# Group norm, 3x3 convolution and nearest-code lookup, each added to the residual

A Trainium2 kernel in raw Bass, and a series of changes to it. Each change is traced through the code, then its result is given.

The kernel streams 16 images through `ring`, an SBUF buffer of 38 slots, each holding a pair of 512-pixel halves; `walk` gives every compute engine the same sequence of pairs. For each pair the scalar engine normalises pixels and splits them into fp16 high parts, Pool and the vector engine build row transforms and low parts, and the tensor engine runs the convolution segments into `ps_m` and the code scores into `ps_score`. The vector engine picks the best code, the sync engine spreads the indices over all partitions, and a one-hot matmul into `ps_code` fetches the code vector. In the tail pairs 256 to 274 no convolution segment remains: the scalar engine scales `ps_code` into `m1` with `scale_codes`, and Pool adds `m1` to the pixels with `add_codes`. Counting semaphores such as `code_done`, `code_scaled` and `out_done` order every hand-over between engines.

## The inputs

The reference program's inputs, by name, type and shape:

~~~text
x: float32 [16, 128, 128, 128]
L0_conv_weight: float32 [128, 128, 3, 3]
L1_conv_embedding: float32 [512, 128]
~~~

## The kernel

This version passes the check below.

~~~python
from contextlib import ExitStack
import numpy as np
import concourse.bass as bass
from concourse import mybir
F32 = mybir.dt.float32
F16 = mybir.dt.float16
I32 = mybir.dt.int32
U32 = mybir.dt.uint32
ALU = mybir.AluOpType
ACT = mybir.ActivationFunctionType
AX = mybir.AxisListType
P = 128
IMGS, H, W = 16, 128, 128
CODES = 512
BLOCKS = CODES // P
TAPS = 9
SEGS = 4
KW = 3
PROW = 2
COUPLES = 2 * PROW
ROWS = 4
CH = ROWS * W
TILES = CH // P
CPI = H // ROWS
PPI = CPI // 2
PAIRS = IMGS * PPI
HALO = 2
GROUP = 4
EPS = 1e-5
L_STAT = PPI + 1
L_LOAD = L_STAT + 1
L_VQZ = PPI + 1
L_VQ = L_VQZ + 1
L_OUT = L_VQ + 1
RING = L_LOAD + L_VQ + 2
ZS = 64.0
WS = 256.0
C_ID, C_GRP, C_CODE = 0, P, 2 * P
C_ALL = 2 * P + BLOCKS
def constants():
    c = np.zeros((P, C_ALL), np.float32)
    c[:, C_ID:C_ID + P] = np.eye(P)
    c[:, C_GRP:C_GRP + P] = np.kron(np.eye(P // GROUP), np.full((GROUP, GROUP), 1.0 / GROUP))
    c[:, C_CODE:C_CODE + BLOCKS] = np.arange(P)[:, None] + P * np.arange(BLOCKS)[None, :]
    return c
def walk(eng, pair):
    def span(lo, hi, on):
        with eng.Fori(lo, hi) as t:
            pair(t, on)
    front = {"stats1", "no_vq"}
    convz = front | {"convz"}
    conv = convz | {"conv", "end"}
    full = conv - {"no_vq"} | {"vqz", "vq", "idx0", "idx1", "out0", "out1"}
    pair(-L_STAT, front)
    with eng.Fori(1, L_STAT - 2) as i:
        pair(i - L_STAT, front)
    pair(-2, front, gn=(1, 0))
    pair(-1, convz, first=0)
    pair(0, conv - {"end"})
    pair(1, conv)
    span(2, PPI - 2, conv)
    pair(PPI - 2, conv, gn=(1, 1))
    pair(PPI - 1, conv, first=1)
    pair(PPI, conv)
    pair(PPI + 1, conv | {"vqz"}, gn=(2, 0))
    pair(PPI + 2, conv - {"no_vq"} | {"vqz", "vq", "idx1"})
    pair(PPI + 3, full)
    span(PPI + 4, 2 * PPI - 2, full)
    with eng.Fori(1, IMGS - 2) as j:
        pair(PPI * j + PPI - 2, full, gn=(1, j + 1))
        pair(PPI * j + PPI - 1, full, first=j + 1)
        pair(PPI * j + PPI, full)
        pair(PPI * j + PPI + 1, full, gn=(2, j))
        with eng.Fori(PPI * j + PPI + 2, PPI * j + 2 * PPI - 2) as t:
            pair(t, full)
    late = full - {"stats1"}
    last = PAIRS - PPI
    pair(last - 2, full, gn=(1, IMGS - 1))
    pair(last - 1, late, first=IMGS - 1)
    pair(last, late)
    pair(last + 1, late, gn=(2, IMGS - 2))
    span(last + 2, PAIRS - 1, late)
    pair(PAIRS - 1, late - {"convz"})
    tail = {"no_conv", "vqz", "vq", "idx0", "idx1", "out0", "out1"}
    pair(PAIRS, tail | {"end"})
    pair(PAIRS + 1, tail, gn=(2, IMGS - 1))
    span(PAIRS + 2, PAIRS + L_VQZ, tail)
    pair(PAIRS + L_VQZ, tail - {"vqz"})
    pair(PAIRS + L_VQ, {"no_conv", "idx0", "out0", "out1"})
def program(nc, x, weight, embedding, const, out, idx_line):
    ctx = ExitStack()
    with ctx:
        def sb(name, shape, dt=F32):
            return ctx.enter_context(nc.sbuf_tensor(name, shape, dt))
        def pb(name, shape, dt=F32):
            return ctx.enter_context(nc.psum_tensor(name, shape, dt))
        def sem(name):
            return ctx.enter_context(nc.semaphore(name))
        ring = sb("ring", [P, RING, COUPLES, 2, W])
        cst = sb("cst", [P, C_ALL])
        id16 = sb("id16", [P, P], F16)
        wT = sb("wT", [P, 2, SEGS * KW, P], F16)
        eT = sb("eT", [P, 2, CODES], F16)
        eR = sb("eR", [P, 2, BLOCKS, P], F16)
        code_bias = sb("code_bias", [P, CODES])
        zb = sb("zb", [P, 2 * COUPLES + HALO, W + HALO])
        t32 = [sb(f"t32{k}", [P, COUPLES, W + HALO]) for k in range(2)]
        th = sb("th", [P, 2, SEGS, COUPLES, W + HALO], F16)
        m1 = sb("m1", [P, COUPLES, W])
        junk = sb("junk", [P, 2 * CH], mybir.dt.bfloat16)
        z32v = sb("z32v", [P, CH])
        zv = [sb(f"zv{h}", [P, 2, CH], F16) for h in range(2)]
        scores = [sb(f"scores{q}", [P, CODES]) for q in range(TILES)]
        best = [sb(f"best{q}", [P, 8]) for q in range(TILES)]
        place = [sb(f"place{h}", [P, TILES, 8], U32) for h in range(2)]
        idx16 = [sb(f"idx16{h}", [P, TILES], F16) for h in range(2)]
        idx_row = [sb(f"idx_row{h}", [P, CH], F16) for h in range(2)]
        onehot = sb("onehot", [P, BLOCKS, CH], F16)
        stat = [None, sb("stat1", [P, 2, PPI, 1]), sb("stat2", [P, 2, PPI, 1])]
        neg_shift = [None, sb("neg_shift1", [P, 1]), sb("neg_shift2", [P, 1])]
        next_shift = sb("next_shift", [P, 1])
        gn_ab = [None, sb("gn_ab1", [P, 2]), sb("gn_ab2", [P, 2])]
        gt = sb("gt", [P, 16])
        small = sb("small", [P, 16])
        conv_scale = small[:, 0:1]
        code_scale = small[:, 1:2]
        neg_conv_scale = small[:, 3:4]
        def scratch(slot, shape):
            n = int(np.prod(shape))
            names = "abc"[:len(shape)]
            flat = ring[:, slot:slot + 2].rearrange("p s c e w -> p (s c e w)")[:, 0:n]
            return flat.rearrange(f"p ({' '.join(names)}) -> p {' '.join(names)}",
                                  **{k: v for k, v in zip(names[1:], shape[1:])})
        S0 = L_LOAD + 1
        w_nat = scratch(S0, [P, TAPS])
        w_scaled = scratch(S0 + 2, [TAPS, P])
        w_hi = scratch(S0 + 4, [SEGS * KW, P // 2]).bitcast(F16)
        w_lo = scratch(S0 + 6, [SEGS * KW, P // 2]).bitcast(F16)
        w_seg = scratch(S0 + 16, [SEGS * KW, P])
        e_nat = scratch(S0 + 8, [BLOCKS, P])
        e_sc = scratch(S0 + 10, [BLOCKS, P])
        diag = scratch(S0 + 12, [BLOCKS, P])
        ones = scratch(S0 + 14, [P])
        ps_m = [pb(f"ps_m{s}", [P, CH]) for s in range(SEGS)]
        ps_score = [pb(f"ps_score{k}", [P, CODES]) for k in range(2)]
        ps_gn = pb("ps_gn", [P, CH])
        ps_code = pb("ps_code", [P, CH])
        ps_t16 = [ps[:, 0:P // 2].bitcast(F16) for ps in (ps_gn, ps_code)]
        loaded = [sem(f"loaded{h}") for h in range(2)]
        stored = [sem(f"stored{h}") for h in range(2)]
        stat_done = [None, sem("stat1_done"), sem("stat2_done")]
        zb_done = sem("zb_done")
        t32_done = sem("t32_done")
        thi_done = sem("thi_done")
        th_done = sem("th_done")
        seg_done = sem("seg_done")
        m1_done = sem("m1_done")
        xm_done = sem("xm_done")
        x1_done = sem("x1_done")
        shift_done = sem("shift_done")
        z32v_done = sem("z32v_done")
        zhv_done = sem("zhv_done")
        zv_done = sem("zv_done")
        score_done = sem("score_done")
        best_done = sem("best_done")
        place_done = sem("place_done")
        idx_done = sem("idx_done")
        idx_saved = sem("idx_saved")
        row_done = sem("row_done")
        onehot_done = sem("onehot_done")
        code_done = sem("code_done")
        code_scaled = sem("code_scaled")
        out_done = sem("out_done")
        gn_dve = sem("gn_dve")
        gn_pe = sem("gn_pe")
        gn_act = sem("gn_act")
        gn_ready = [None, sem("gn_ready1"), sem("gn_ready2")]
        in_const, in_w, in_e = sem("in_const"), sem("in_w"), sem("in_e")
        su_dve = sem("su_dve")
        su_pe = sem("su_pe")
        su_pool = sem("su_pool")
        GN_DVE = 13
        GN_MEANS, GN_DIST, GN_VAR = 4, 7, 8
        NO_CONV = 2 * (PAIRS - L_VQ) - 2
        xv = x.rearrange("b c (k h r) w -> c b k h (r w)", h=2, r=ROWS)
        ov = out.rearrange("b c (k h r) w -> c b k h (r w)", h=2, r=ROWS)
        def pixels(pair):
            return ring[:, pair % RING, :, :, :].rearrange("p c e w -> p (c e w)")
        def slot(pair, h):
            return pixels(pair)[:, h * CH:(h + 1) * CH]
        def rows(pair, e):
            return ring[:, pair % RING, :, e, :]
        d = [zb[:, 2 * (i // 2):2 * (i // 2) + 2 * COUPLES, :].rearrange(
            "p (k e) w -> p k e w", e=2)[:, :, i % 2, :] for i in range(4)]
        seg_input = [(d[1], d[2], ALU.add), (d[2], d[1], ALU.subtract),
                     (d[0], d[2], ALU.subtract), (d[1], d[3], ALU.subtract)]
        def couples(ps):
            return ps[:, :].rearrange("p (k w) -> p k w", w=W)
        code_pixels = ps_code[:, :].rearrange("p (w r) -> p r w", r=TILES)
        def gn_turn(k, m):
            if isinstance(m, int) and (k, m) in ((1, 0), (2, IMGS - 1)):
                return 0 if k == 1 else 2 * m + 1
            return 2 * m - 1 if k == 1 else 2 * m + 2
        def gn_half(gn):
            return None if gn is None else 2 - gn[0]
        def hold(eng, s, value):
            if not isinstance(value, int):
                value = eng.to_reg(value)
                eng.wait_ge(in_const, 16)
            eng.wait_ge(s, value)
        def lo(eng, t, s):
            hold(eng, thi_done, SEGS * (t + 1) + s + 1)
            eng.tensor_tensor(th[:, 1, s, :, :], t32[s % 2][:, :, :], th[:, 0, s, :, :],
                              ALU.subtract).then_inc(th_done, 1)
        def add_m1(eng, t, e):
            hold(eng, m1_done, t + 1)
            eng.tensor_tensor(rows(t, e), rows(t, e), m1[:, :, :], ALU.add).then_inc(xm_done, 1)
        block = ctx.enter_context(nc.Block())
        @block.sync
        def _(sp):
            sp.dma_start(cst[:, :], const).then_inc(in_const, 16)
            sp.dma_start(w_nat.rearrange("p a b -> p (a b)"),
                         weight.rearrange("o c i j -> o (c i j)")).then_inc(in_w, 16)
            sp.dma_start(e_nat, embedding.rearrange("(b k) c -> k b c", k=P)).then_inc(in_e, 16)
            def load(p, h):
                if not (isinstance(p, int) and p == 0):
                    sp.wait_ge(loaded[h], 16 * p)
                sp.dma_start(slot(p, h), xv[:, p // PPI, p % PPI, h, :]).then_inc(loaded[h], 16)
            def store(p, h):
                values = 2 * p + h + 1, 16 * p
                if not isinstance(p, int):
                    values = [sp.to_reg(n) for n in values]
                sp.wait_ge(out_done, values[0])
                if not (isinstance(p, int) and p == 0):
                    sp.wait_ge(stored[h], values[1])
                sp.dma_start(ov[:, p // PPI, p % PPI, h, :], slot(p, h)).then_inc(stored[h], 16)
            def spread(w, h):
                values = 16 * w, w + 1, 16 * (w + 1), w - 1
                if not isinstance(w, int):
                    values = [sp.to_reg(n) for n in values]
                if not (isinstance(w, int) and w < 1):
                    sp.wait_ge(row_done, values[0])
                sp.wait_ge(idx_done, values[1])
                sp.dma_start(idx_line.rearrange("(p r) -> p r", r=TILES),
                             idx16[1 - h][:, :]).then_inc(idx_saved, 16)
                if not (isinstance(w, int) and w < 2):
                    sp.wait_ge(onehot_done, values[3])
                sp.wait_ge(idx_saved, values[2])
                sp.dma_start(idx_row[1 - h][:, :], idx_line.partition_broadcast(P)).then_inc(row_done, 16)
            for p in range(L_LOAD - L_STAT):
                for h in range(2):
                    load(p, h)
            def pair(t, on, first=None, gn=None):
                for h in range(2):
                    if "stats1" in on and not (isinstance(t, int) and t + L_LOAD >= PAIRS):
                        if "reuse" in on:
                            sp.wait_ge(stored[h], 16 * (t + L_LOAD - RING + 1))
                        load(t + L_LOAD, h)
                    if f"idx{h}" in on:
                        spread(2 * (t - L_VQ) + h - 1, h)
                    if f"out{h}" in on:
                        store(t - L_OUT, h)
            walk_loads(sp, pair, lambda: sp.wait_ge(su_dve, SU_DONE))
            for h in range(2):
                sp.wait_ge(stored[h], 16 * PAIRS)
        @block.scalar
        def _(act):
            def gn_root(gn):
                hold(act, gn_dve, GN_DVE * gn_turn(*gn) + GN_VAR)
                nc.scalar.activation(gt[:, 11:12], gt[:, 10:11], ACT.Sqrt).then_inc(gn_act, 1)
            def shift1(p):
                hold(act, loaded[0], 16 * (p + 1))
                nc.scalar.mul(neg_shift[1][:, :], pixels(p)[:, 0:1], -1.0).then_inc(shift_done, 1)
                hold(act, shift_done, p // PPI + 1)
            def stats(k, p, last):
                for k0, p0 in last:
                    hold(act, stat_done[k0], 2 * (p0 + 1))
                for n, func in enumerate((ACT.Identity, ACT.Square)):
                    if n == 1:
                        hold(act, stat_done[k], 2 * p + 1)
                    nc.scalar.activation(junk[:, :], pixels(p), func, bias=neg_shift[k][:, :],
                                         accum_out=stat[k][:, n, p % PPI, :]
                                         ).then_inc(stat_done[k], 1)
            scalars = dict(bias=gn_ab[1][:, 1:2], scale=gn_ab[1][:, 0:1])
            def z_halo(t, first):
                p = t + 1
                if first is not None:
                    hold(act, gn_ready[1], p // PPI + 1)
                if not (isinstance(t, int) and p == 0):
                    hold(act, t32_done, SEGS * p)
                    hold(act, zb_done, 3 * p)
                if first is not None:
                    last = ring[:, (p + PPI - 1) % RING, COUPLES - 1, :, :]
                    nc.scalar.activation(zb[:, 0:HALO, HALO:], last, ACT.Identity,
                                         **scalars).then_inc(zb_done, 1)
                else:
                    nc.scalar.copy(zb[:, 0:HALO, :], zb[:, 2 * COUPLES:, :]).then_inc(zb_done, 1)
            def z_rows(t, first):
                p = t + 1
                hold(act, zb_done, 3 * p + 1)
                nc.scalar.activation(zb[:, HALO:, HALO:],
                                     pixels(p).rearrange("p (r w) -> p r w", w=W), ACT.Identity,
                                     **scalars).then_inc(zb_done, 1)
                hold(act, zb_done, 3 * p + 2)
                r0 = HALO if first is None else 0
                nc.scalar.copy(zb[:, r0:, 0:HALO], zb[:, r0:, W:]).then_inc(zb_done, 1)
            def hi(t, s):
                n = SEGS * (t + 1) + s
                hold(act, t32_done, n + 1)
                if not (isinstance(t, int) and t < 0):
                    hold(act, seg_done, n - SEGS + 1)
                nc.scalar.copy(th[:, 0, s, :, :], t32[s % 2][:, :, :]).then_inc(thi_done, 1)
            def z_vq(t, h):
                c = 2 * (t - L_VQZ) + h
                hold(act, gn_ready[2], (t - L_VQZ) // PPI + 1)
                if not (isinstance(t, int) and c < 1):
                    hold(act, zv_done, c)
                nc.scalar.activation(z32v[:, :], slot(t - L_VQZ, h), ACT.Identity,
                                     bias=gn_ab[2][:, 1:2], scale=gn_ab[2][:, 0:1]
                                     ).then_inc(z32v_done, 1)
            def hi_vq(t, h):
                c = 2 * (t - L_VQZ) + h
                if not (isinstance(t, int) and c < 2):
                    hold(act, score_done, TILES * (c - 1))
                hold(act, z32v_done, c + 1)
                nc.scalar.copy(zv[h][:, 0, :], z32v[:, :]).then_inc(zhv_done, 1)
            def scale_codes(t, h):
                y = 2 * (t - L_VQ) + h - 2
                hold(act, code_done, y + 1)
                hold(act, xm_done, 2 * PAIRS)
                hold(act, out_done, y)
                nc.scalar.mul(m1[:, :, :], code_pixels, code_scale).then_inc(code_scaled, 1)
            def pair(t, on, first=None, gn=None):
                k2 = gn is not None and gn[0] == 2
                if "convz" in on:
                    z_halo(t, first)
                if "convz" in on:
                    z_rows(t, first)
                if "no_conv" in on and "out0" in on and (k2 or "vqz" not in on):
                    scale_codes(t, 0)
                if "conv" in on:
                    hold(act, seg_done, SEGS * t + 1)
                    if not (isinstance(t, int) and t < 1):
                        hold(act, xm_done, 2 * t)
                    nc.scalar.mul(m1[:, :, :], couples(ps_m[0]), conv_scale).then_inc(m1_done, 1)
                if "convz" in on:
                    hi(t, 0)
                if "stats1" in on:
                    p = t + L_STAT
                    if first is not None:
                        shift1(p)
                    for h in range(2):
                        hold(act, loaded[h], 16 * (p + 1))
                    if "end" in on and not (isinstance(t, int) and t < 2):
                        before = [(2, t - 2)]
                    else:
                        before = [] if isinstance(p, int) and p == 0 else [(1, p - 1)]
                    stats(1, p, before)
                if "convz" in on:
                    hi(t, 1)
                if "vqz" in on and not k2:
                    z_vq(t, 0)
                    hi_vq(t, 0)
                if "no_conv" in on and "vqz" in on and not k2:
                    scale_codes(t, 0)
                if k2:
                    gn_root(gn)
                if "vqz" in on and k2:
                    z_vq(t, 0)
                    hi_vq(t, 0)
                if "convz" in on:
                    hi(t, 2)
                if "end" in on:
                    hold(act, x1_done, 4 * t)
                    if "vqz" in on:
                        hold(act, gn_ready[2], (t - 1) // PPI)
                    stats(2, t - 1, [(1, t + L_STAT)] if "stats1" in on else [(2, t - 2)])
                if "vqz" in on:
                    z_vq(t, 1)
                    hi_vq(t, 1)
                if "no_conv" in on and "out1" in on:
                    scale_codes(t, 1)
                if "convz" in on:
                    hi(t, 3)
                if gn is not None and gn[0] == 1:
                    gn_root(gn)
            shift1(0)
            walk(act, pair)
        @block.gpsimd
        def _(pool):
            pool.wait_ge(su_dve, SU_EMAX)
            nc.gpsimd.partition_all_reduce(small[:, 9:10], small[:, 8:9], P,
                                           bass.bass_isa.ReduceOp.max).then_inc(su_pool, 1)
            def transform(t, s):
                p = t + 1
                if s == 0:
                    hold(pool, zb_done, 3 * (p + 1))
                n = SEGS * p + s
                if not (isinstance(n, int) and n < 2):
                    hold(pool, th_done, n - 1)
                a, b, op = seg_input[s]
                nc.gpsimd.tensor_tensor(t32[s % 2][:, :, :], a, b, op).then_inc(t32_done, 1)
            def lo_vq(t, h):
                hold(pool, zhv_done, 2 * (t - L_VQZ) + h + 1)
                nc.gpsimd.tensor_tensor(zv[h][:, 1, :], z32v[:, :], zv[h][:, 0, :],
                                        ALU.subtract).then_inc(zv_done, 1)
            def add_codes(t, h):
                y = 2 * (t - L_VQ) + h - 2
                hold(pool, code_scaled, y - NO_CONV + 1)
                nc.gpsimd.tensor_tensor(slot(t - L_OUT, h), slot(t - L_OUT, h), m1[:, :, :].rearrange(
                    "p k w -> p (k w)"), ALU.add).then_inc(out_done, 1)
            def pair(t, on, first=None, gn=None):
                if "no_vq" in on:
                    if "convz" in on:
                        for s in range(SEGS):
                            transform(t, s)
                    if "vqz" in on:
                        for h in range(2):
                            lo_vq(t, h)
                    return
                k2 = gn is not None and gn[0] == 2
                if "no_conv" in on:
                    if k2:
                        add_codes(t, 0)
                    if "vqz" in on:
                        lo_vq(t, 0)
                    if not k2:
                        add_codes(t, 0)
                    if "vqz" in on:
                        lo_vq(t, 1)
                    add_codes(t, 1)
                    return
                if "convz" in on:
                    transform(t, 0)
                    transform(t, 1)
                    lo(pool, t, 0)
                if "conv" in on:
                    for e in range(2):
                        add_m1(pool, t, e)
                if "convz" in on:
                    transform(t, 2)
                    lo(pool, t, 1)
                if "vqz" in on and not k2:
                    lo_vq(t, 0)
                if "convz" in on:
                    transform(t, 3)
                if "vqz" in on and k2:
                    lo_vq(t, 0)
                if "convz" in on:
                    lo(pool, t, 2)
                if "vqz" in on:
                    lo_vq(t, 1)
                if "convz" in on:
                    lo(pool, t, 3)
            walk(pool, pair)
        @block.tensor
        def _(pe):
            pe.wait_ge(su_dve, SU_SPLIT)
            n = 0
            for tap in range(SEGS * KW):
                for part, src in enumerate((w_hi, w_lo)):
                    if n >= 2:
                        pe.wait_ge(su_dve, SU_SPLIT + n - 1)
                    nc.tensor.transpose(ps_t16[n % 2], src[:, tap, :],
                                        id16[:, :]).then_inc(su_pe, 1)
                    n += 1
            for b in range(BLOCKS):
                for part in range(2):
                    pe.wait_ge(su_dve, SU_SPLIT + n - 1)
                    nc.tensor.transpose(ps_t16[n % 2], eR[:, part, b, :],
                                        id16[:, :]).then_inc(su_pe, 1)
                    n += 1
            for b in range(BLOCKS):
                mm = nc.tensor.matmul(ps_score[0][:, b * P:(b + 1) * P], ones, diag[:, b, :],
                                      start=True, stop=True)
            mm.then_inc(su_pe, 1)
            pe.wait_ge(su_dve, SU_DONE)
            def gn_sums(gn, step):
                turn = gn_turn(*gn)
                grp = cst[:, C_GRP:C_GRP + P]
                if step == 0:
                    pe.wait_ge(gn_dve, GN_DVE * turn + GN_MEANS)
                    nc.tensor.matmul(ps_gn[:, 0:2], grp, gt[:, 2:4],
                                     start=True, stop=True).then_inc(gn_pe, 1)
                else:
                    pe.wait_ge(gn_dve, GN_DVE * turn + GN_DIST)
                    nc.tensor.matmul(ps_gn[:, 2:3], grp, gt[:, 7:8],
                                     start=True, stop=True).then_inc(gn_pe, 1)
            products = [(j, wp, zp) for j in range(KW) for wp, zp in ((0, 0), (1, 0), (0, 1))]
            def segment(t, s, part):
                if part == 0:
                    pe.wait_ge(th_done, SEGS * t + s + 1)
                    if not (isinstance(t, int) and t < 1):
                        if s == 0:
                            pe.wait_ge(m1_done, t)
                        else:
                            pe.wait_ge(x1_done, 4 * (t - 1) + s + 1)
                for n in (range(5), range(5, len(products)))[part]:
                    j, wp, zp = products[n]
                    mm = nc.tensor.matmul(couples(ps_m[s]), wT[:, wp, KW * s + j, :],
                                          th[:, zp, s, :, HALO - j:HALO - j + W],
                                          start=(n == 0), stop=(n == len(products) - 1))
                if part:
                    mm.then_inc(seg_done, 1)
            def pair(t, on, first=None, gn=None):
                for h in range(2):
                    v = 2 * (t - L_VQ) + h
                    w = v - 1
                    for q in range(TILES):
                        if "vq" in on:
                            if q == 0:
                                pe.wait_ge(zv_done, v + 1)
                            if not (isinstance(t, int) and TILES * v + q < 2):
                                pe.wait_ge(best_done, TILES * v + q - 1)
                            tile = slice(q * P, (q + 1) * P)
                            ps = ps_score[q % 2][:, :]
                            nc.tensor.matmul(ps, zv[h][:, 0, tile], eT[:, 0, :], start=True, stop=False)
                            nc.tensor.matmul(ps, zv[h][:, 0, tile], eT[:, 1, :], start=False, stop=False)
                            nc.tensor.matmul(ps, zv[h][:, 1, tile], eT[:, 0, :],
                                             start=False, stop=True).then_inc(score_done, 1)
                        if f"out{h}" in on and q == 3:
                            y = w - 1
                            pe.wait_ge(onehot_done, y + 1)
                            if not (isinstance(t, int) and y < 1):
                                pe.wait_ge(out_done, y)
                            for b in range(BLOCKS):
                                for part in range(2):
                                    mm = nc.tensor.matmul(
                                        ps_code[:, :], eR[:, part, b, :], onehot[:, b, :],
                                        start=(b == 0 and part == 0),
                                        stop=(b == BLOCKS - 1 and part == 1))
                            mm.then_inc(code_done, 1)
                        if "conv" in on:
                            segment(t, 2 * h + q // 2, q % 2)
                        if h == gn_half(gn) and q >= 2:
                            gn_sums(gn, q - 2)
            walk(pe, pair)
        @block.vector
        def _(dve):
            v = nc.vector
            steps = [0]
            def link(ins):
                steps[0] += 1
                ins.then_inc(su_dve, 1)
                dve.wait_ge(su_dve, steps[0])
            dve.wait_ge(in_w, 16)
            link(v.tensor_reduce(small[:, 4:5], w_nat.rearrange("p a b -> p (a b)"), AX.X, ALU.max,
                                 apply_absolute_value=True))
            dve.wait_ge(in_e, 16)
            link(v.tensor_reduce(small[:, 5:6], e_nat.rearrange("p a b -> p (a b)"), AX.X, ALU.max,
                                 apply_absolute_value=True))
            link(v.tensor_copy(small[:, 8:9], small[:, 5:6]))
            assert steps[0] == SU_EMAX
            dve.wait_ge(su_pool, 1)
            link(v.tensor_copy(small[:, 5:6], small[:, 9:10]))
            link(v.tensor_scalar(small[:, 4:6], small[:, 4:6], 2.0 ** -100, 2.0 ** 100, ALU.max, ALU.min))
            link(v.tensor_scalar(small[:, 10:12].bitcast(I32), small[:, 4:6].bitcast(I32), 0x7F800000,
                                 None, ALU.bitwise_and))
            link(v.reciprocal(small[:, 6:8], small[:, 10:12]))
            link(v.tensor_scalar(small[:, 6:8], small[:, 6:8], WS, None, ALU.mult))
            link(v.tensor_scalar(conv_scale, small[:, 10:11], 1.0 / (WS * ZS), None, ALU.mult))
            link(v.tensor_scalar(neg_conv_scale, conv_scale, -1.0, None, ALU.mult))
            link(v.tensor_scalar(code_scale, small[:, 11:12], 1.0 / WS, None, ALU.mult))
            link(v.tensor_scalar(small[:, 2:3], small[:, 11:12], -0.5 * ZS / WS, None, ALU.mult))
            link(v.tensor_scalar(w_scaled, w_nat.rearrange("p c t -> p t c"), small[:, 6:7], None, ALU.mult))
            f0, f1, f2 = (w_scaled[:, KW * i:KW * i + KW, :] for i in (2, 1, 0))
            seg = [w_seg[:, KW * s:KW * s + KW, :] for s in range(SEGS)]
            link(v.tensor_copy(seg[2], f0))
            link(v.tensor_copy(seg[3], f2))
            link(v.tensor_tensor(f0, f0, f2, ALU.add))
            link(v.tensor_tensor(seg[0], f0, f1, ALU.add))
            link(v.tensor_tensor(seg[1], f0, f1, ALU.subtract))
            link(v.tensor_scalar(w_seg[:, 0:2 * KW, :], w_seg[:, 0:2 * KW, :], 0.5, None, ALU.mult))
            link(v.tensor_copy(w_hi, w_seg))
            link(v.tensor_tensor(w_lo, w_seg, w_hi, ALU.subtract))
            link(v.tensor_scalar(e_sc, e_nat, small[:, 7:8], None, ALU.mult))
            link(v.tensor_copy(eR[:, 0], e_sc))
            link(v.tensor_tensor(eR[:, 1], e_sc, eR[:, 0], ALU.subtract))
            link(v.tensor_tensor(e_nat, e_sc, e_sc, ALU.mult))
            link(v.tensor_reduce(small[:, 12:16], e_nat, AX.X, ALU.add))
            dve.wait_ge(in_const, 16)
            for b in range(BLOCKS):
                link(v.tensor_scalar(diag[:, b, :], cst[:, C_ID:C_ID + P], small[:, 12 + b:13 + b],
                                     None, ALU.mult))
            link(v.memset(ones, 1.0))
            for k in range(TILES):
                link(v.memset(best[k][:, :], 3.0e38))
            link(v.tensor_copy(id16[:, :], cst[:, C_ID:C_ID + P]))
            assert steps[0] == SU_SPLIT
            n = 0
            for tap in range(SEGS * KW):
                for part in range(2):
                    dve.wait_ge(su_pe, n + 1)
                    v.tensor_copy(wT[:, part, tap, :], ps_t16[n % 2]
                                  ).then_inc(su_dve, 1)
                    n += 1
            for b in range(BLOCKS):
                for part in range(2):
                    dve.wait_ge(su_pe, n + 1)
                    v.tensor_copy(eT[:, part, b * P:(b + 1) * P], ps_t16[n % 2]
                                  ).then_inc(su_dve, 1)
                    n += 1
            dve.wait_ge(su_pe, n + 1)
            v.tensor_scalar(code_bias[:, :], ps_score[0][:, :], small[:, 2:3], None,
                            ALU.mult).then_inc(su_dve, 1)
            dve.wait_ge(su_dve, SU_DONE)
            def gn_part(gn, part):
                k, m = gn
                turn = gn_turn(k, m)
                def col(n):
                    return gt[:, n:n + 1]
                def after(step):
                    hold(dve, gn_dve, GN_DVE * turn + step)
                if part == "means":
                    hold(dve, stat_done[k], 2 * PPI * (m + 1))
                    v.tensor_reduce(gt[:, 0:2], stat[k][:, :, :, 0], AX.X, ALU.add).then_inc(gn_dve, 1)
                    after(1)
                    v.tensor_scalar(gt[:, 4:6], gt[:, 0:2], 1.0 / (H * W), None,
                                    ALU.mult).then_inc(gn_dve, 1)
                    after(2)
                    v.tensor_tensor(col(2), col(4), neg_shift[k][:, :], ALU.subtract).then_inc(gn_dve, 1)
                    v.scalar_tensor_tensor(col(3), col(4), col(4), col(5), ALU.mult,
                                           ALU.subtract).then_inc(gn_dve, 1)
                elif part == "distance":
                    hold(dve, gn_pe, 2 * turn + 1)
                    v.tensor_copy(gt[:, 8:10], ps_gn[:, 0:2]).then_inc(gn_dve, 1)
                    v.tensor_tensor(col(6), col(2), ps_gn[:, 0:1], ALU.subtract).then_inc(gn_dve, 1)
                    after(6)
                    v.tensor_tensor(col(7), col(6), col(6), ALU.mult).then_inc(gn_dve, 1)
                elif part == "variance":
                    hold(dve, gn_pe, 2 * turn + 2)
                    after(7)
                    v.scalar_tensor_tensor(col(10), ps_gn[:, 2:3], EPS, col(9),
                                           ALU.add, ALU.subtract).then_inc(gn_dve, 1)
                else:
                    hold(dve, gn_act, turn + 1)
                    v.reciprocal(col(12), col(11)).then_inc(gn_dve, 1)
                    after(9)
                    v.scalar_tensor_tensor(col(13), col(12), col(10), col(12), ALU.mult,
                                           ALU.mult).then_inc(gn_dve, 1)
                    after(10)
                    v.tensor_scalar(col(14), col(13), -0.5, 1.5, ALU.mult, ALU.add).then_inc(gn_dve, 1)
                    if k == 2:
                        v.tensor_copy(neg_shift[2][:, :], next_shift[:, :]).then_inc(gn_dve, 1)
                    else:
                        to = neg_shift[2] if isinstance(m, int) and m == 0 else next_shift
                        v.tensor_scalar(to[:, :], col(2), -1.0, None, ALU.mult).then_inc(gn_dve, 1)
                    if not (isinstance(m, int) and m == 0):
                        if k == 1:
                            hold(dve, zb_done, 3 * PPI * m)
                        else:
                            hold(dve, z32v_done, CPI * m)
                    after(12)
                    v.scalar_tensor_tensor(gn_ab[k][:, 0:1], col(14), ZS, col(12), ALU.mult,
                                           ALU.mult).then_inc(gn_dve, 1)
                    after(GN_DVE)
                    v.scalar_tensor_tensor(gn_ab[k][:, 1:2], col(8), -1.0, gn_ab[k][:, 0:1],
                                           ALU.mult, ALU.mult).then_inc(gn_ready[k], 1)
            def pair(t, on, first=None, gn=None):
                for h in range(2):
                    c = 2 * (t - L_VQ) + h
                    w = c - 1
                    def top(q):
                        if "vq" not in on:
                            return
                        hold(dve, score_done, TILES * c + q + 1)
                        if not (isinstance(t, int) and c < 1):
                            hold(dve, place_done, TILES * (c - 1) + q + 1)
                        v.tensor_tensor_reduce(scores[q][:, :], ps_score[q % 2][:, :],
                                               code_bias[:, :], 1.0, -3.0e38, ALU.add, ALU.max,
                                               best[q][:, 0:1]).then_inc(best_done, 1)
                    def find(c, q, h):
                        hold(dve, best_done, TILES * c + q + 1)
                        v.max_index(place[h][:, q, :], best[q][:, :],
                                    scores[q][:, :]).then_inc(place_done, 1)
                    def add(p, s, e, scale, step):
                        if step > 2:
                            hold(dve, x1_done, 4 * p + step - 2)
                        v.scalar_tensor_tensor(rows(p, e), couples(ps_m[s]), scale, rows(p, e),
                                               ALU.mult, ALU.add).then_inc(x1_done, 1)
                    top(0)
                    if first is not None and h == 0:
                        gn_part((1, first), "scalars")
                    if f"idx{h}" in on:
                        find(w, TILES - 1, 1 - h)
                    if "end" in on and h == 0:
                        hold(dve, seg_done, SEGS * t)
                        add(t - 1, 3, 1, neg_conv_scale, 4)
                    if h == gn_half(gn):
                        gn_part(gn, "means")
                    if "no_vq" in on and h == 0:
                        if "convz" in on:
                            lo(dve, t, 0)
                        if "conv" in on:
                            for e in range(2):
                                add_m1(dve, t, e)
                        if "convz" in on:
                            lo(dve, t, 1)
                    if gn is not None and gn[0] == 2 and h == 1:
                        gn_part(gn, "variance")
                    if "conv" in on and h == 1:
                        hold(dve, seg_done, SEGS * t + 2)
                        hold(dve, xm_done, 2 * (t + 1))
                        add(t, 1, 0, conv_scale, 1)
                        add(t, 1, 1, neg_conv_scale, 2)
                    if f"idx{h}" in on:
                        hold(dve, place_done, TILES * (w + 1))
                        if not (isinstance(t, int) and w < 2):
                            hold(dve, idx_saved, 16 * (w - 1))
                        v.tensor_copy(idx16[1 - h][:, :], place[1 - h][:, :, 0]).then_inc(idx_done, 1)
                    if f"out{h}" in on:
                        y = w - 1
                        hold(dve, row_done, 16 * (y + 1))
                        if not (isinstance(t, int) and y < 1):
                            hold(dve, code_done, y)
                        for b in range(BLOCKS):
                            last = v.tensor_scalar(onehot[:, b, :], idx_row[h][:, :],
                                                   cst[:, C_CODE + b:C_CODE + b + 1], None,
                                                   ALU.is_equal)
                        last.then_inc(onehot_done, 1)
                    if gn is not None and gn[0] == 2 and h == 1:
                        gn_part(gn, "scalars")
                    top(1)
                    if "vq" in on:
                        find(c, 0, h)
                    top(2)
                    if "vq" in on:
                        find(c, 1, h)
                    if h == gn_half(gn):
                        gn_part(gn, "distance")
                    top(3)
                    if "vq" in on:
                        find(c, 2, h)
                    if f"out{h}" in on and "no_conv" not in on:
                        hold(dve, code_done, w)
                        out_pixels = slot(t - L_OUT, h).rearrange("p (r w) -> p r w", w=P)
                        v.scalar_tensor_tensor(out_pixels, code_pixels, code_scale, out_pixels,
                                               ALU.mult, ALU.add).then_inc(out_done, 1)
                    if "conv" in on and h == 1:
                        hold(dve, seg_done, SEGS * t + 3)
                        add(t, 2, 0, conv_scale, 3)
                    if "no_vq" in on and "convz" in on and h == 1:
                        lo(dve, t, 2)
                        lo(dve, t, 3)
                if gn is not None and gn[0] == 1:
                    gn_part(gn, "variance")
            walk(dve, pair)
SU_EMAX = 3
SU_SPLIT = 36
SU_DONE = SU_SPLIT + 2 * (SEGS * KW + BLOCKS) + 1
def walk_loads(sp, pair, setup_over):
    with sp.Fori(0, L_STAT) as i:
        pair(i - L_STAT, {"stats1"})
    setup_over()
    with sp.Fori(0, L_VQ) as t:
        pair(t, {"stats1"})
    pair(L_VQ, {"stats1", "idx1"})
    full = {"stats1", "idx0", "idx1", "out0", "out1"}
    pair(L_OUT, full)
    pair(L_OUT + 1, full | {"reuse"})
    with sp.Fori(L_OUT + 2, PAIRS - L_LOAD) as t:
        pair(t, full | {"reuse"})
    with sp.Fori(PAIRS - L_LOAD, PAIRS + L_VQ) as t:
        pair(t, full - {"stats1"})
    pair(PAIRS + L_VQ, {"idx0", "out0", "out1"})
def kernel(x, L0_conv_weight, L1_conv_embedding):
    import concourse.bacc as bacc
    from concourse.bass_utils import run_bass_kernel_spmd
    nc = bacc.Bacc("TRN2", target_bir_lowering=False, num_devices=1)
    arrays, args = {}, []
    for name, a in (("x", x), ("weight", L0_conv_weight), ("embedding", L1_conv_embedding),
                    ("const", constants())):
        a = np.ascontiguousarray(a)
        arrays[f"in_{name}"] = a
        args.append(nc.dram_tensor(f"in_{name}", a.shape, mybir.dt.from_np(a.dtype),
                                   kind="ExternalInput").ap())
    args.append(nc.dram_tensor("out_0", x.shape, F32, kind="ExternalOutput").ap())
    args.append(nc.dram_tensor("idx_line", (CH,), F16, kind="Internal").ap())
    program(nc, *args)
    r = run_bass_kernel_spmd(nc, [arrays], core_ids=[0])
    return r.results[0]["out_0"]
~~~

## The check

Each version is built for the chip and then run in the instruction-level simulator with its race detector on. The run must end, and the outputs must be finite and agree with the reference within bounds. A version can fail by a data race (a PSUM bank conflict among them), a semaphore race, a deadlock, NaN or inf, wrong values, a read of memory that it has not written, or a refusal by the build. The simulator fills memory that was never written with NaN and refuses most reads of bytes that still belong to an earlier tile.

## Change 1, to the kernel above

~~~diff
--- before.py
+++ after.py
@@ -336,7 +336,7 @@
                     z_halo(t, first)
                 if "convz" in on:
                     z_rows(t, first)
-                if "no_conv" in on and "out0" in on and (k2 or "vqz" not in on):
+                if "no_conv" in on and "out0" in on:
                     scale_codes(t, 0)
                 if "conv" in on:
                     hold(act, seg_done, SEGS * t + 1)
@@ -361,8 +361,8 @@
                 if "vqz" in on and not k2:
                     z_vq(t, 0)
                     hi_vq(t, 0)
-                if "no_conv" in on and "vqz" in on and not k2:
-                    scale_codes(t, 0)
+                if "no_conv" in on and "out1" in on:
+                    scale_codes(t, 1)
                 if k2:
                     gn_root(gn)
                 if "vqz" in on and k2:
@@ -378,8 +378,6 @@
                 if "vqz" in on:
                     z_vq(t, 1)
                     hi_vq(t, 1)
-                if "no_conv" in on and "out1" in on:
-                    scale_codes(t, 1)
                 if "convz" in on:
                     hi(t, 3)
                 if gn is not None and gn[0] == 1:
@@ -418,17 +416,12 @@
                         for h in range(2):
                             lo_vq(t, h)
                     return
-                k2 = gn is not None and gn[0] == 2
                 if "no_conv" in on:
-                    if k2:
-                        add_codes(t, 0)
-                    if "vqz" in on:
-                        lo_vq(t, 0)
-                    if not k2:
-                        add_codes(t, 0)
-                    if "vqz" in on:
-                        lo_vq(t, 1)
-                    add_codes(t, 1)
+                    for h in range(2):
+                        if f"out{h}" in on:
+                            add_codes(t, h)
+                        if "vqz" in on:
+                            lo_vq(t, h)
                     return
                 if "convz" in on:
                     transform(t, 0)
@@ -440,6 +433,7 @@
                 if "convz" in on:
                     transform(t, 2)
                     lo(pool, t, 1)
+                k2 = gn is not None and gn[0] == 2
                 if "vqz" in on and not k2:
                     lo_vq(t, 0)
                 if "convz" in on:
@@ -518,7 +512,9 @@
                             nc.tensor.matmul(ps, zv[h][:, 0, tile], eT[:, 1, :], start=False, stop=False)
                             nc.tensor.matmul(ps, zv[h][:, 1, tile], eT[:, 0, :],
                                              start=False, stop=True).then_inc(score_done, 1)
-                        if f"out{h}" in on and q == 3:
+                        if "conv" in on:
+                            segment(t, 2 * h + q // 2, q % 2)
+                        if f"out{h}" in on and q == 2:
                             y = w - 1
                             pe.wait_ge(onehot_done, y + 1)
                             if not (isinstance(t, int) and y < 1):
@@ -530,8 +526,6 @@
                                         start=(b == 0 and part == 0),
                                         stop=(b == BLOCKS - 1 and part == 1))
                             mm.then_inc(code_done, 1)
-                        if "conv" in on:
-                            segment(t, 2 * h + q // 2, q % 2)
                         if h == gn_half(gn) and q >= 2:
                             gn_sums(gn, q - 2)
             walk(pe, pair)
~~~

The change moves both tail `scale_codes` calls earlier, interleaves `add_codes` with `lo_vq`, and issues the `ps_code` matmuls at `q == 2`, after `segment`. Two things are to be checked: whether `code_done` can be reached before `gn_root` where `scale_codes(t, 1)` precedes it, and whether `code_scaled` and `out_done` still order each write of `m1` against the `add_codes` that reads it.

Within one pair, `scale_codes(t, 1)` precedes `gn_root` only at t = 257, where y = 477 and the wait is `code_done` >= 478. The tensor engine issues that group in half 1 at `q == 2`. The q = 2 scores before it, with v = 479, wait for `best_done` >= 1917, raised by `top(0)`. The group waits for `onehot_done` >= 478 and `out_done` >= 477. The vector engine writes `onehot` before `gn_part(gn, "scalars")`, the part that holds `gn_act`, and 477 comes from `add_codes(257, 0)`, Pool's first work of the pair. None of this needs `gn_root`.

The 19 tail pairs each hold "out0" and "out1", so y runs once through 474 to 511. `scale_codes` raises `code_scaled` to y - 473, the value `add_codes` for y waits on. The write for y holds `out_done` >= y, from 475 upward the completed add of y - 1; y = 474 follows `xm_done` >= 512, every `add_m1` read. Between the adds, `lo_vq(t, 0)` waits for `hi_vq(t, 0)`, whose predecessors need this pair's Pool work only through `add_codes(t, 0)`.

Verdict: it passes the check.

Result: the version passed the check.

## Change 2, on top of change 1

~~~diff
--- before.py
+++ after.py
@@ -361,8 +361,8 @@
                 if "vqz" in on and not k2:
                     z_vq(t, 0)
                     hi_vq(t, 0)
-                if "no_conv" in on and "out1" in on:
-                    scale_codes(t, 1)
+                if "no_conv" in on and "vqz" in on and not k2:
+                    scale_codes(t, 0)
                 if k2:
                     gn_root(gn)
                 if "vqz" in on and k2:
@@ -378,6 +378,8 @@
                 if "vqz" in on:
                     z_vq(t, 1)
                     hi_vq(t, 1)
+                if "no_conv" in on and "out1" in on:
+                    scale_codes(t, 1)
                 if "convz" in on:
                     hi(t, 3)
                 if gn is not None and gn[0] == 1:
~~~

The change puts `scale_codes(t, 1)` back after `hi_vq(t, 1)` and adds a `scale_codes(t, 0)` under `"vqz" in on and not k2`, beside the early call. Two things are to be checked: whether the interleaved `add_codes` and `lo_vq` order can progress against the scalar engine's order, and whether each half raises `code_scaled` once, with `m1` left unwritten while `add_codes` reads it.

At t = 256 the scalar engine issues `scale_codes(t, 0)`, `z_vq(t, 0)`, `hi_vq(t, 0)`, the added `scale_codes(t, 0)`, `stats`, `z_vq(t, 1)`, `hi_vq(t, 1)` and `scale_codes(t, 1)`. Pool issues `add_codes(t, 0)`, `lo_vq(t, 0)`, `add_codes(t, 1)`, `lo_vq(t, 1)`. `z_vq(256, 1)` holds `zv_done` >= 479, supplied by `lo_vq(256, 0)` ahead of `add_codes(256, 1)`, so the two orders can progress.

Here `gn` is None, so `k2` is false and both guards of `scale_codes(t, 0)` are true. Both calls have y = 474 and hold `code_done` >= 475, `xm_done` >= 512 and `out_done` >= 474. The first raises `code_scaled` to 1, and Pool's `add_codes(256, 0)` starts reading `m1`. Its completion would make `out_done` 475, but the repeat asks only for 474, which the vector engine's earlier adds had reached. The holds of `z_vq` and `hi_vq` between the calls, `zv_done` >= 478 and `score_done` >= 1908 among them, do not cover that read either.

The repeat can overwrite `m1` under the read, a data race. Its increment to 2 also admits `add_codes(256, 1)` before `scale_codes(256, 1)`, but only after this write.

Verdict: it fails with a data race.

Result: the version failed with a data race.

~~~text
RaceCondition: Single-core race (core 0)
WRITE(m1) without proper synchronization with prior op READ(m1) which is Pool instruction #2934, but this WRITE is only synchronized with Pool instructions through #2933.
Prior Instruction I-3426 :  PL TensorTensor wait:S[code_scaled]>=1 out=[dt.float32@ring_set+9216:[[38912, 128], [1, 512]]] in=[dt.float32@ring_set+9216:[[38912, 128], [1, 512]], dt.float32@m1_set:[[512, 128], [1, 512]]] op=AluOpType.add  update:S[out_done]++1
Current Instruction I-2452 : ACT Activation wait:S[out_done]>=474 out=[dt.float32@m1_set:[[512, 128], [1, 512]]] in=[dt.float32@ps_code_set:[[512, 128], [1, 4], [4, 128]], 0, dt.float32@small_set+1:[[16, 128], [1, 1]], 0] func=ActivationFunctionType.Identity  update:S[code_scaled]++1
~~~

## Change 3, to the kernel above

~~~diff
--- before.py
+++ after.py
@@ -518,7 +518,9 @@
                             nc.tensor.matmul(ps, zv[h][:, 0, tile], eT[:, 1, :], start=False, stop=False)
                             nc.tensor.matmul(ps, zv[h][:, 1, tile], eT[:, 0, :],
                                              start=False, stop=True).then_inc(score_done, 1)
-                        if f"out{h}" in on and q == 3:
+                        if "conv" in on:
+                            segment(t, 2 * h + q // 2, q % 2)
+                        if f"out{h}" in on and q == 2:
                             y = w - 1
                             pe.wait_ge(onehot_done, y + 1)
                             if not (isinstance(t, int) and y < 1):
@@ -530,8 +532,6 @@
                                         start=(b == 0 and part == 0),
                                         stop=(b == BLOCKS - 1 and part == 1))
                             mm.then_inc(code_done, 1)
-                        if "conv" in on:
-                            segment(t, 2 * h + q // 2, q % 2)
                         if h == gn_half(gn) and q >= 2:
                             gn_sums(gn, q - 2)
             walk(pe, pair)
~~~

The change issues the code matmuls into `ps_code` at `q == 2` instead of `q == 3` and places `segment` ahead of them. Two things are to be checked: whether the tensor engine's waits on `onehot_done` and `out_done` can be met before the `q == 3` scores are issued, and whether `segment`'s waits on `th_done`, `m1_done` and `x1_done` can be met without the code matmuls that now follow.

In the half of index y the vector engine issues `top(0)`, the `idx16` copy and the `onehot` loop, and only then `top(1)` to `top(3)`. The loop holds `row_done` >= 16(y + 1) and `code_done` >= y, both fed by the half before. In half 1 of a convolution pair `seg_done` >= 4t + 2 and `xm_done` >= 2t + 2 stand before the loop; of the tensor engine they need half 0's segments. Up to y = 474, `out_done` >= y is raised by the vector engine in the preceding half. From y = 475 `add_codes` for y - 1 raises it: for y = 475 it follows `hi_vq(256, 0)`, which holds `score_done` >= 1908, the scores of half 0. At t = 257 `scale_codes(257, 0)` stands before `gn_root`. Neither wait needs its own half's q = 3 scores.

At q = 2 `segment` starts s = 2h + 1; at q = 3 part 1 has no wait. `th_done` and `m1_done` >= t come from pair t - 1. For s = 1, `x1_done` >= 4t - 2 also does; for s = 3, 4t comes from `add(t - 1, 3, 1, neg_conv_scale, 4)` in half 0. The code group splits an accumulation in `ps_m[s]`, but its start clears only its own bank (the Trainium skill, "PSUM — Partial Sum Buffer"), and `ps_code` fills another 2 KiB bank.

Verdict: it passes the check.

Result: the version passed the check.
